# A change to a kernel

A Trainium2 kernel in raw Bass. Each change is traced through the code before it is run; then its result is given, and at the end why.

## The inputs

From the reference program:

~~~python
kernel_name = 'mk_flamingo_gated_d2_seqx_r8_c0b0f7'
~~~

The reference program's inputs, by name, type and shape:

~~~text
x: float32 [64, 64, 256]
ctx_512: float32 [64, 64, 64]
g_xattn: float32 [2]
g_ffn: float32 [2]
L0_ffn_gate_w: float32 [64, 256]
L0_ffn_gu_w: float32 [64, 128, 256]
L0_ffn_dp_w: float32 [64, 256, 64]
L0_ffn_sh_gate_w: float32 [64, 256]
L0_ffn_sh_up_w: float32 [64, 256]
L0_ffn_sh_down_w: float32 [256, 64]
L0_ffn_sh_gate1_w: float32 [1, 256]
L1_xattn_Wc: float32 [256, 256]
L1_xattn_bc: float32 [256]
L1_ffn_w_fc: float32 [1024, 256]
L1_ffn_w_proj: float32 [256, 1024]
~~~

## The kernel

This version passes the check below. Parts that the changes do not touch are left out, as marked.

~~~python
import numpy as np
import concourse.bass as bass
from concourse import mybir
ALU = mybir.AluOpType
ACT = mybir.ActivationFunctionType
AX = mybir.AxisListType
F32 = mybir.dt.float32
F16 = mybir.dt.float16
BF16 = mybir.dt.bfloat16
I32 = mybir.dt.int32
RMAX = bass.bass_isa.ReduceOp.max
P = 128
B, S, H = 64, 64, 256
C = 64
NT = B * S // P
G = 4
E, I = 64, 64
# ... lines 18 to 21 left out
KT = H // P
FF = 1024
NF = FF // P
PW = KT * 2 * P + H
SMW = 4 * 64
EW = 3 * H
SW = KT * P + H
EX1 = E + 1
XW = 2 * H
NHALF = 2
HT = NT // NHALF
HTOK = HT * P
TILES = 192
GT = 4
NG = TILES // GT
NRAW = 3
QT = 4
NQ = NT // QT
NB = NQ // NHALF
NSENT = 2
FRESH = {3: 0, 4: 3}
ALONE = 3
NYA = 4
FIRST_ADD = NG + 4
RS = HTOK + P
XROWS = E * RS + P
YROWS = TILES * P
EPS = 1e-5
FP8_MAX = 448.0
GRID = float(2 ** 20)
FLOOR = 1.5 * 2.0 ** 14
# ... lines 53 to 58 stand in the diff
FD = 4
LAST = NT + 2
LAYERS = ((8, 8), (4, 16))
def const_columns():
    at, out = 0, {}
    for name, width in (("ident", P), ("ones0", 4 * 8), ("ones1", 2 * 4)):
        out[name] = (at, width)
        at += width
    return out, at
def attention_table():
    cols, width = const_columns()
    t = np.zeros((P, width), np.float32)
    r = np.arange(P)[:, None]
    def put(name, block):
        a, w = cols[name]
        t[:, a:a + w] = block.reshape(P, w)
    put("ident", np.eye(P))
    for layer, (nk, d) in enumerate(LAYERS):
        pair = np.arange(nk // 2)[None, :, None]
        head = 2 * pair + (r[:, :, None] >= S)
        put(f"ones{layer}", np.arange(nk)[None, None, :] == head)
# ... lines 80 to 86 stand in the diff
def route_table():
    cols, width = route_columns()
    t = np.zeros((P, width), np.float32)
    r = np.arange(P)[:, None]
    def put(name, block):
        a, w = cols[name]
        t[:, a:a + w] = block
    put("tri", (r < np.arange(P)[None, :]) * 1.0)
    put("ones", np.ones((P, P)))
    put("ident", np.eye(P))
# ... lines 97 to 102 stand in the diff
    at, out = 0, {}
    for name, width in (("tix", TILES), ("t128", TILES), ("thr", HT), ("ebase", 1)):
        out[name] = (at, at + width)
        at += width
    return out, at
def tile_table():
    cols, width = tile_columns()
    t = np.zeros((P, width), np.float32)
    def put(name, block):
        a, z = cols[name]
        t[:, a:z] = block
    put("tix", np.arange(TILES)[None, :])
    put("t128", np.arange(TILES)[None, :] * P + P)
    put("thr", np.arange(HT)[None, :] * P)
    put("ebase", np.minimum(np.arange(P), E - 1)[:, None] * RS + P)
    return t
def mask_table():
    r, out = np.arange(P)[:, None], []
    for nk, d in LAYERS:
        k = np.arange(nk)[None, :]
        own = (r % C) // d == k
        signed = np.where(r < C, r // d == k, -1.0 * (r - C == k))
        out += [np.repeat(m.astype(np.float16), S, axis=1) for m in (own, signed)]
    return np.ascontiguousarray(np.concatenate(out, axis=1)).view(np.float32)
def const_table():
    routes = np.ascontiguousarray(route_table().astype(np.float16)).view(np.float32)
    return np.concatenate([attention_table(), routes, tile_table(), mask_table()], axis=1)
# ... lines 130 to 158 left out
def flamingo_block(nc, x_in, ctx, ctxT, gates, consts, wpairs, wsmall, wshdown, wc_in, bc_in, wfc_in, wproj_in, out):
    sb = lambda name, shape, dt=F32: nc.alloc_sbuf_tensor(name, shape, dt)
    sem = nc.alloc_semaphore
# ... lines 162 to 180 left out
    arena = sb("arena", [P, arena_bytes // 4])
    used = [0]
    def carve(shape, dt=F32):
        n = int(np.prod(shape))
        size = 4 if dt in (F32, I32) else 2
        a = used[0]
        used[0] += -(-n * size // 64) * 16
        assert used[0] <= arena_bytes // 4 - NT * 8, used[0] * 4
        v = arena[:, a:a + -(-n * size // 4)]
        if dt != F32:
            v = v.bitcast(dt)
        if len(shape) == 2:
            v = v.rearrange("p (a b) -> p a b", b=shape[1])
        if len(shape) == 3:
            v = v.rearrange("p (a b c) -> p a b c", b=shape[1], c=shape[2])
        if len(shape) == 4:
            v = v.rearrange("p (a b c d) -> p a b c d", b=shape[1], c=shape[2], d=shape[3])
        return v
    W8 = arena[:, arena_bytes // 4 - NT * 8:].rearrange("p (t k) -> p t k", k=8)
    W0 = C + 8
    KM = carve([2 * 8 * S], F16)
    VD = [carve([2, 4 * W0]) for _ in range(2)]
    lasting = used[0]
    XG = [carve([G, C + W0]) for _ in range(2)]
    after_xg = used[0]
    Q1 = [carve([G, P], F16) for _ in range(2)]
    Q2 = [carve([G, P], F16) for _ in range(2)]
    KD1 = [carve([2, 8 * S], F16) for _ in range(2)]
    KD2 = [carve([2, 8 * S], F16) for _ in range(2)]
    EX = [carve([512]) for _ in range(4)]
    PVS = carve([G, P])
    RC = carve([G, 8])
    ON = [carve([H]) for _ in range(2)]
    ont_at = used[0]
    stage = [(carve([2 * KT, 2, I]), carve([2, H])) for _ in range(2)]
    used[0] = ont_at
    ONT = [carve([KT, P]) for _ in range(2)]
    XD = [carve([H]) for _ in range(2)]
    rcols, RCW = route_columns()
    tcols, TCW = tile_columns()
    used[0] = 0
    TAB = carve([NHALF, 2, TILES], I32)
    late_row = carve([HT, 8], I32)
    gap_at = used[0]
# ... lines 225 to 232 stand in the diff
    mv0, ve0, rs0 = (AM[:, a:a + QT * c].rearrange("p (t c) -> p t c", c=c) for a, c in ((0, 2), (8, 1), (12, 1)))
    own_mr = AM[:, :].rearrange("p (t c) -> p t c", c=2)
    kept = V[:, :, :].rearrange("p b c -> p (b c)")
    kept16 = kept.bitcast(F16)
    in_kept = [kept16[:, QT * XW * n:QT * XW * (n + 1)].rearrange("p (i w) -> p i w", i=QT) for n in range(4)]
    in_stage = arena[:, ont_at:ont_at + QT * XW // 2].bitcast(F16).rearrange("p (i w) -> p i w", i=QT)
    tiles_c = arena[:, ont_at:ont_at + TCW]
    ROW = [in_kept[0], in_kept[1], in_stage, in_kept[0]] + in_kept
    P1 = [arena[:, ont_at + QT * XW // 2:ont_at + QT * XW // 2 + HT * E].rearrange("p (t e) -> p t e", e=E), carve([HT, E])]
    ver_own = carve([HT, 1])
    rows_at = used[0]
    XN = carve([QT, H])
    XT = carve([2 * KT, QT * P], F16)
    LG = carve([QT, E + 1])
    v8, p8 = carve([QT, 8]), carve([QT, 8])
    nv, su, ri = (carve([QT, 1]) for _ in range(3))
    th, sg = ([carve([QT, 1]) for _ in range(2)] for _ in range(2))
    quarter = carve([1])
    MR, EXL = carve([QT, E]), carve([QT, E])
    MK, MS = carve([QT, E], F16), carve([E])
    SUM = [carve([E], F16) for _ in range(2)]
    INN = carve([QT * P])
    SIH, SIL = carve([QT * P], F16), carve([QT * P], F16)
# ... lines 256 to 262 stand in the diff
    RO = carve([NHALF, TILES])
# ... lines 264 to 281 stand in the diff
    R, HS = ([carve([CH]) for _ in range(4)] for _ in range(2))
    CC, UU = ([carve([CH], BF16) for _ in range(4)] for _ in range(2))
    U8 = [carve([NF - FD, CH], BF16) for _ in range(2)]
    assert used[0] <= 4 * 4 * CH
    used[0] = 4 * 4 * CH
    YO = [carve([2 * H]) for _ in range(2)]
# ... lines 288 to 292 left out
    WP = fr[:, 10240:10240 + NF * H]
    wc = fr[:, 22528:23040].rearrange("p (k h) -> p k h", k=KT)
    MINE = [[a[:, 8 * H * n:8 * H * (n + 1)].rearrange("p (k h) -> p k h", k=8) for n in range(2)] for a in (kept, fr[:, 18432:22528])]
# ... lines 296 to 300 left out
    WP8 = hb[:, 10240:10240 + NF * H].rearrange("p (f h) -> p f h", f=NF)
# ... lines 302 to 307 left out
    ident = cv("ident")
    tpb = [bank[n].bitcast(F16)[:, 0:4 * KT * P].rearrange("p (i n t) -> p i n t", i=2, n=2 * KT) for n in range(2)]
    gub = [bank[2 + n] for n in range(2)]
    yb = [[bank[4 + 2 * n + m].rearrange("p (q h) -> p q h", q=2) for m in range(2)] for n in range(2)]
    def tcv(name):
        a, z = tcols[name]
        return tiles_c[:, a:z]
# ... lines 315 to 321 stand in the diff
    sent = [sem(f"sent{i}") for i in range(NSENT)]
    d_fill = sem("d_fill")
    d_ys = [sem(f"d_ys{i}") for i in range(2)]
    d_x, d_kt, d_ctx = ([sem(f"{n}{part}") for part in range(parts)] for n, parts in (("d_x", 3), ("d_kt", 2), ("d_ctx", 2)))
    FIRST = ((0, 8), (8, B))
    PIECES = (FIRST[0],) + tuple((8 + 14 * n, 22 + 14 * n) for n in range(4))
    d_wf = sem("d_wf")
    stored = [sem(f"stored{i}") for i in range(2)]
    kt_hi, kv_ready, tanh_done = sem("kt_hi"), sem("kv_ready"), sem("tanh_done")
    whi_done, wlo_done = sem("whi_done"), sem("wlo_done")
    half_set = sem("half_set")
    side_v = side_s = sem("side")
    lnames = ("stats", "mv", "ve", "rs", "out")
    LNA = {n: sem("ln_" + n) for n in lnames}
    LND = {n: sem("lnd_" + n) for n in lnames}
# ... lines 337 to 340 left out
    A = [{n: sem(f"{n}{layer}") for n in names if layer or n not in later} for layer in range(2)]
# ... lines 342 to 346 left out
    def gu_view(t, at):
        return RW[:, bass.ds(2 * t, 2), at:at + KT * P].rearrange("p e (m i) -> p e m i", i=I)
    def tile_x(t):
        return x[:, bass.ds(t, 1), :].rearrange("p a h -> p (a h)") if not known(t) else x[:, t, :]
    def span(layer, part):
        return (HT * part, HT * (part + 1)) if layer == 0 else (0, NT)
    def attention_shape(layer):
        nk, d = LAYERS[layer]
        return nk, d, nk // 2, C + nk, G * nk * S // 512, nk // 4
    rnames = ("hi", "lo", "tp", "xt", "lg", "top", "ex", "inner", "place", "rk", "small", "split", "gu", "sth", "sih", "sih2", "sdn",
              "xadd", "cn", "table", "est")
# ... lines 358 to 368 stand in the diff
        return len(INNER_STEPS) * b + INNER_STEPS.index(step) + 1
    def place_at(step, b):
        return len(PLACE) * b + PLACE.index(step) + 1
    mnames = ("xd", "gu", "sl", "cb", "in", "ih", "ih2", "il", "dn", "ye", "ya")
    M = {n: sem("m_" + n) for n in mnames}
    NGG = NHALF * NG
# ... lines 375 to 377 left out
    F = {n: sem("f_" + n) for n in fnames}
    with nc.Block() as block:
# ... lines 380 to 383 left out
        def scattered(eng, count):
            for i in range(NSENT):
                eng.wait_ge(sent[i], 16 * 8 // NSENT * count)
        @block.sync
        def _(sp):
            sp.dma_start(cst[:, :], consts[:, 0:CW]).then_inc(d_small, 16)
            sp.dma_start(KM.bitcast(F32), masks(0)).then_inc(d_small, 16)
            sp.dma_start(x[:, 0:4, :], xv[:, 0:4, :]).then_inc(d_x[0], 16)
            for n, g in enumerate(gates):
                sp.dma_start(gate[:, 2 * n:2 * n + 2], g.rearrange("(a d) -> a d", a=1).to_broadcast([P, 2])).then_inc(d_small, 16)
            def keys(part):
                b0, b1 = FIRST[part]
                for half in range(2):
                    sp.dma_start(KF[half * C:(half + 1) * C, b0 * S:b1 * S], ctxT[:, b0 * S:b1 * S]).then_inc(d_kt[part], 16)
            def values(part):
                b0, b1 = FIRST[part]
                for half in range(2):
# ... lines 401 to 413 stand in the diff
            sp.dma_start(x[:, 12:NT, :], xv[:, 12:NT, :]).then_inc(d_x[2], 16)
            sp.wait_ge(half_set, 3)
            def pads(n):
                e0, e1 = E * n // (NPAIR - 2), E * (n + 1) // (NPAIR - 2)
                for h in range(NHALF):
                    pad = xs[h][0:E * RS, :].rearrange("(e r) w -> r e w", r=RS)[0:P]
                    sp.dma_start(pad[:, e0:e1, :], ZERO.unsqueeze(1).to_broadcast([P, e1 - e0, H])).then_inc(d_fill, 16)
# ... lines 421 to 430 stand in the diff
                sp.dma_start(smf.rearrange("p k w -> p (k w)"), wsmall).then_inc(d_route, 16)
            route_constants(0)
            for half in range(2):
                sp.dma_start(shared[half * I:(half + 1) * I, :], wshdown).then_inc(d_route, 16)
            sp.wait_ge(d_route, 16 * 4)
            for n in range(NPAIR - 2):
                pads(n)
            route_constants(1)
# ... lines 439 to 445 stand in the diff
                for half in range(2):
                    sp.dma_start(V[half * S:(half + 1) * S, n * 8:n * 8 + 8, :], ctx[n * 8:n * 8 + 8].rearrange("b t c -> t b c")).then_inc(d_ctx[n > 0], 16)
            def rows(g):
                h, a = g // NG, g % NG * GT
                _, v = nc.values_load_multi_w_load_instructions(TAB[0:1, h, 1, a:a + GT], engines=[sp.engine], min_val=0, max_val=XROWS - P,
                                                                skip_runtime_bounds_check_because="the table's rows all lie inside")
                return v
            def fetch(g):
                v = rows(g)
                if g >= NRAW:
                    sp.wait_ge(R_["tp"], TURNS + 2 * (g - NRAW + 1))
                for q in range(GT):
                    sp.dma_start(RAW[g % NRAW][:, q, :].bitcast(F32), xs[g // NG][bass.ds(v[q], P), :]).then_inc(d_xr[g % 4], 16)
            def store(g):
                sp.wait_ge(M["ye"], g + 1)
                sp.wait_ge(M["ya"], g + 1)
                a = g % NG * GT * P
                sp.dma_start(ys[g // NG][a:a + GT * P, :].rearrange("(p q) h -> p q h", q=GT), YS[g % 2]).then_inc(d_ys[g % 2], 16)
            for g in range(3):
                fetch(g)
            for g in range(NGG + 1):
                if g + 3 == NG:
                    scattered(sp, NT)
# ... lines 469 to 480 left out
            sp.dma_start(KM[:, 0:2 * 4 * S].bitcast(F32), masks(1)).then_inc(d_late, 16)
            sp.dma_start(WF, wfc_in).then_inc(d_wf, 16)
            sp.dma_start(WP, wproj_in).then_inc(d_wf, 16)
            sp.dma_start(wc, wc_in).then_inc(d_late, 16)
            sp.dma_start(bc, bc_in.rearrange("(a d) -> a d", a=1)).then_inc(d_late, 16)
            with sp.Fori(0, NCH) as c:
                for i in range(2):
                    sp.wait_ge(F["y_done"], 2 * c + i + 1)
                    stand_alone(sp, side_s)
                    sp.dma_start(ov[:, bass.ds(c * TPC + 2 * i, 2), :], YO[i].rearrange("p (a h) -> p a h", h=H)).then_inc(stored[i], 16)
# ... lines 491 to 493 left out
        def _(pool):
# ... lines 495 to 504 left out
            def rstd(slots, mean_var, shifted, dst, l, n, count):
                pool.tensor_tensor(shifted[:, slots, :], mean_var[:, slots, 1:2], epsilon[:, :].unsqueeze(1).to_broadcast([P, count, 1]), ALU.add).then_inc(l["ve"], 1)
                pool.wait_ge(l["ve"], n)
                pool.tensor_tensor(dst[:, slots, :], shifted[:, slots, :], neghalf[:, :].unsqueeze(1).to_broadcast([P, count, 1]), ALU.pow).then_inc(l["rs"], count)
            def attention(layer, a):
                nk, d, npair, w, _, _ = attention_shape(layer)
                ones = cv(f"ones{layer}")
                if layer == 0:
                    pool.wait_ge(d_small, 16 * 4)
# ... lines 514 to 520 left out
                for j in range(2):
                    for b in range(2):
                        pool.tensor_copy(VD[j][:, b, 0:npair * w].rearrange("p (n w) -> p n w", w=w)[:, :, C:w],
                                         ones.rearrange("p (n k) -> p n k", k=nk)).then_inc(a["vd_set"], 1)
                def step(t, j):
# ... lines 526 to 537 left out
                    if layer == 0 and inside(t, 0, HT):
                        for n in (2 * t, 2 * t + 1):
                            pool.wait_ge(whi_done, 2 * n + 2)
                            pool.tensor_tensor(gu_view(n, SW), stage[n % 2][0].rearrange("p m e i -> p e m i"), gu_view(n, 0), ALU.subtract).then_inc(wlo_done, 1)
                            pool.wait_ge(wlo_done, 2 * n + 1)
                            stand_alone(pool, side_v)
                            pool.tensor_tensor(RW[I:P, 2 * n:2 * n + 2, KT * P:SW], stage[n % 2][1][I:P],
                                               RW[I:P, 2 * n:2 * n + 2, KT * P:SW], ALU.subtract).then_inc(wlo_done, 1)
                            pool.wait_ge(wlo_done, 2 * n + 2)
# ... lines 547 to 557 left out
            def gather(n):
# ... lines 559 to 563 left out
                pool.indirect_dma_start(MINE[t // HT][t % 2][:, k, :], None, ys[t // HT],
                                        bass.IndirectOffsetOnAxis(ap=idx[:, t, k:k + 1], axis=0)).then_inc(d_ya[n % NYA], 16)
            attention(0, A[0])
            for part in range(NHALF):
# ... lines 568 to 570 left out
                for b in range(1, ALONE):
                    own = slice(QT * b, QT * (b + 1))
                    pool.wait_ge(LNA["mv"], seen + QT * (b + 1))
                    deviations(*(v[:, own, :] for v in (mvr, ver, rsr)), QT)
                for t in range(HT * part, HT * (part + 1)):
                    b, i = t // QT, t % QT
                    if t == HT * part + 2:
                        own = slice(QT * ALONE, HT)
# ... lines 579 to 583 left out
                    pool.wait_ge(R_["place"], place_at("index", b))
                    for n in range(t * 8, t * 8 + 8):
                        if n >= NSENT:
                            pool.wait_ge(sent[n % NSENT], 16 * (n // NSENT))
                        pool.indirect_dma_start(xs[part], bass.IndirectOffsetOnAxis(ap=at_row[part][:, t % HT, n % 8:n % 8 + 1], axis=0), ROW[b][:, i, :].bitcast(F32), None).then_inc(sent[n % NSENT], 16)
# ... lines 589 to 595 left out
            for c in range(1, NCH):
# ... lines 597 to 599 left out
                pool.tensor_tensor(ux, ux, cx, ALU.add).then_inc(F["u_done"], 1)
                pool.wait_ge(F["u_done"], c + 1)
                pool.tensor_tensor(X8[:, :, c * CH:(c + 1) * CH], ux.rearrange("p (k t) -> p k t", k=KT),
                                   cx.rearrange("p (k t) -> p k t", k=KT), ALU.subtract).then_inc(F["x8_ready"], 1)
        @block.scalar
        def _(act):
# ... lines 606 to 611 left out
            act.wait_ge(d_small, 16 * 4)
# ... lines 613 to 618 left out
            def attention(layer, a, part=0):
# ... lines 620 to 622 left out
                def blocks(v, half):
                    at = v[half * S:(half + 1) * S, 0, half * d:(half + 1) * d]
                    return bass.AP(at.tensor, at.offset, [list(at.ap[0]), [4 * W0, 2], [w + 2 * d, npair], [1, d]])
# ... lines 626 to 628 left out
                def exps(t, j, u):
                    n = t * 2 * nsc + u
                    back = 4 // (2 * nsc)
                    if past(t, back):
                        act.wait_ge(a["pv_ready"], t - back + 1)
                    act.wait_ge(a["sc_ready"], n + 1)
# ... lines 635 to 644 stand in the diff
                    if within(t):
                        for u in range(nsc):
                            exps(t, j, u)
                    if layer == 0 and part == 0 and within(t):
                        high_weights(2 * t)
                    if within(t):
# ... lines 651 to 662 left out
                    if layer == 1 and within(t - 1):
                        act.wait_ge(a["ont_ready"], t)
                        act.copy(ONT[1 - j], bank[7][:, 0:H].rearrange("p (k t) -> p k t", k=KT)).then_inc(a["onts_ready"], 1)
# ... lines 666 to 671 left out
                    if within(t + 2):
# ... lines 673 to 678 left out
                        for half in range(2):
                            act.copy(blocks(VD[j], half), V[half * S:(half + 1) * S, bass.ds((t + 2) * 2, 2), :]
                                     .rearrange("p b (n r) -> p b n r", r=2 * d)[:, :, :, half * d:(half + 1) * d]).then_inc(a["vd_ready"], 1)
                    if layer == 0 and known(t) and -1 <= t < 3:
                        high_keys(t + 2)
                    if layer == 1 and within(t - 3):
                        act.wait_ge(F["tp_ready"], t - 2)
                        act.copy(XF[:, :, bass.ds((t - 3) * P, P)], bank[0][:, 0:H].rearrange("p (k t) -> p k t", k=KT)).then_inc(F["xf_ready"], 1)
# ... lines 687 to 693 left out
            def high(b):
                act.wait_ge(LNA["out"], HT * (b // NB + 1) + QT * (b + 1))
                if b in FRESH:
                    scattered(act, QT * (FRESH[b] + 1))
                act.copy(ROW[b][:, :, 0:H], XN).then_inc(R_["hi"], 1)
# ... lines 699 to 706 left out
            def shared_gate(b):
# ... lines 708 to 710 left out
                act.activation(INN[0:I], bank[5][0:I, :], ACT.Tanh, scale=0.5).then_inc(R_["sth"], 1)
            def exps_of(b):
                act.wait_ge(R_["top"], top_at("negated", b))
                if b >= 1:
                    act.wait_ge(R_["place"], place_at("weighted", b - 1))
                for i in range(QT):
                    mm = act.activation(EXL[:, i, :], LG[:, i, 0:E], ACT.Exp, bias=nv[:, i, :])
                mm.then_inc(R_["ex"], 1)
                if b >= 2:
                    act.wait_ge(R_["inner"], inner_at("gain", b - 2))
                act.activation(th[b % 2], LG[:, :, E:E + 1], ACT.Tanh, scale=0.5).then_inc(R_["ex"], 1)
            def shared_high(b):
# ... lines 723 to 725 left out
                act.copy(SIH[0:I], INN[0:I]).then_inc(R_["sih"], 1)
            for part in range(NHALF):
                first, end = NB * part, NB * (part + 1)
# ... lines 729 to 731 left out
                if part == 0:
                    act.wait_ge(d_route, 16 * 4)
                    act.copy(RW[:, E, 0:KT * P].rearrange("p (k w) -> p k w", k=KT), smf[:, :, E:E + 2 * I]).then_inc(R_["split"], 1)
                    act.copy(RW[:, E, KT * P:SW], shared).then_inc(R_["split"], 1)
                turned(first)
                for s in range(first + 1, end + 1):
                    if s < end:
                        high(s)
                    shared_gate(s - 1)
                    exps_of(s - 1)
                    if s < end:
                        turned(s)
                    shared_high(s - 1)
            def turned_rows(g):
                act.wait_ge(R_["tp"], TURNS + 2 * g + 1)
                if g >= 2:
                    act.wait_ge(M["gu"], (g - 2) * GT + 2)
                act.copy(XTP[g % 2][:, :, 0:2 * P].rearrange("p n (i t) -> p n i t", i=2), tpb[0].rearrange("p i n t -> p n i t")).then_inc(R_["xt"], 1)
            turned_rows(0)
            for g in range(NGG + 1):
                j = g % 2
                if g + 1 < NGG:
                    turned_rows(g + 1)
                if g < NGG:
                    act.wait_ge(M["gu"], (g + 1) * GT)
                    if g >= 2:
                        act.wait_ge(M["in"], g - 1)
                    act.activation(SL[j], gub[j][0:I, :], ACT.Silu).then_inc(M["sl"], 1)
# ... lines 760 to 762 left out
                    act.copy(IH[j][0:I], IN[j].rearrange("p (q t) -> p q t", q=GT)).then_inc(M["ih"], 1)
# ... lines 764 to 797 left out
        def _(dve):
            def low_keys(n):
                b0, b1 = PIECES[n]
                dve.wait_ge(kt_hi, n + 1)
                dve.tensor_tensor(KL[0:C, b0:b1, :].rearrange("p b t -> p (b t)"), KF[0:C, b0 * S:b1 * S],
                                  KH[0:C, b0:b1, :].rearrange("p b t -> p (b t)"), ALU.subtract).then_inc(kv_ready, 1)
# ... lines 804 to 809 left out
            def norm(j, dst, src, done):
# ... lines 811 to 813 left out
                dve.tensor_scalar(dst[-1], src, mean, dev, ALU.subtract, ALU.mult).then_inc(done, 1)
            def rooted(t):
                return min(t + 4, NT) + min(max(t - 2, 0), NT)
            def everywhere(dst, n, turns, done):
                dve.wait_ge(F["amx"], turns)
                dve.tensor_reduce(dst, bank[7][:, 0:n * P].rearrange("p (n t) -> p n t", n=n), AX.X, ALU.max).then_inc(done, 1)
            def biggest(dst, src, done):
                dve.tensor_reduce(dst, src, AX.X, ALU.max, apply_absolute_value=True).then_inc(done, 1)
# ... lines 822 to 835 left out
            def quantise(src, inv, cc, uu, n, kind):
# ... lines 837 to 839 left out
                dve.scalar_tensor_tensor(uu, src, inv, cc, ALU.mult, ALU.add).then_inc(F[kind + "u_done"], 1)
            def weight_rounding(n):
                part = slice((n % 2) * 2 * CH, (n % 2 + 1) * 2 * CH)
                src = (WF, WP)[n // 2][:, part]
                dst = (WF8, WP8)[n // 2].rearrange("p k f -> p (k f)")[:, part]
                quantise(src, FS[:, 12 + n // 2:13 + n // 2], CW8[n % 2], UW8[n % 2], n, "w")
                dve.wait_ge(F["wu_done"], n + 1)
                dve.tensor_tensor(dst, UW8[n % 2], CW8[n % 2], ALU.subtract).then_inc(F["w8_ready"], 1)
            def attention(layer, a, part=0):
# ... lines 849 to 853 left out
                if layer == 0 and part == 1:
                    dve.wait_ge(R_["sdn"], NB)
                    dve.wait_ge(R_["sih"], NB)
# ... lines 857 to 860 left out
                else:
                    dve.wait_ge(d_late, 16 * 3)
                def diagonal(t, dst, keys, n, done):
                    m = KM[:, n * nk * S:(n + 1) * nk * S].rearrange("p (k t) -> p k t", k=nk)
                    dve.tensor_tensor(dst[:, :, 0:nk * S].rearrange("p b (k t) -> p b k t", k=nk),
                                      keys[:, bass.ds(t * 2, 2), :].unsqueeze(2).to_broadcast([P, 2, nk, S]),
                                      m.unsqueeze(1).to_broadcast([P, 2, nk, S]), ALU.mult).then_inc(done, 1)
                def heads(ap):
                    return ap.rearrange("p (k g d) -> p g k d", g=G, d=d)
                def maxima(t, j, u):
                    n = t * nmx + u + 1
                    dve.wait_ge(a["mx_ready"], n)
                    dve.tensor_reduce(XG[j][:, u * gpu:(u + 1) * gpu, 2 * C:C + w],
                                      bank[2 + u % 2][:, :].rearrange("p (g k t) -> p g k t", g=gpu, t=S),
                                      AX.X, ALU.max).then_inc(a["mx_done"], 1)
# ... lines 876 to 878 left out
                def step(t, j):
# ... lines 880 to 927 left out
                    if within(t - 1) and layer == 0:
                        dve.wait_ge(a["on_ready"], t)
                        dve.scalar_tensor_tensor(tile_x(t - 1), ON[1 - j], tg[:, 0:1], tile_x(t - 1), ALU.mult, ALU.add).then_inc(a["x_done"], 1)
                    if within(t + 2):
                        dve.wait_ge(a["q_hi"], t + 3)
                        dve.tensor_tensor(Q1[j][C:P], bank[0][C:P, :].rearrange("p (g s) -> p g s", g=G),
                                          Q1[j][C:P], ALU.subtract).then_inc(a["q_ready"], 1)
# ... lines 935 to 948 left out
                    if within(t - 1) and layer == 1:
                        dve.wait_ge(a["y_ready"], t)
                        dve.scalar_tensor_tensor(tile_x(t - 1), bank[1][:, 0:H], tg[:, 1:2], tile_x(t - 1), ALU.mult, ALU.add).then_inc(a["x_done"], 1)
# ... lines 952 to 976 left out
            def add(n, end):
                if 0 <= n < end:
# ... lines 979 to 982 left out
                    dve.scalar_tensor_tensor(tile_x(t), MINE[t // HT][t % 2][:, k, :], W8[:, t, k:k + 1], tile_x(t), ALU.mult, ALU.add).then_inc(M["cb"], 1)
# ... lines 984 to 986 left out
            def normalise(b):
                if b >= 1:
                    dve.wait_ge(R_["lo"], b)
                part, own = b // NB, b % NB > 0
                dve.wait_ge(LNA["rs"], HT * (2 * part + 1) + QT * (b % NB + 1))
# ... lines 992 to 995 left out
            def low(b):
                dve.wait_ge(R_["hi"], b + 1)
                dve.tensor_tensor(ROW[b][:, :, H:2 * H], XN, ROW[b][:, :, 0:H], ALU.subtract).then_inc(R_["lo"], 1)
            def shared_inner(b):
                dve.wait_ge(R_["sth"], b + 1)
                dve.scalar_tensor_tensor(INN[0:I], INN[0:I], 1.0, bank[5][0:I, :], ALU.add, ALU.mult).then_inc(R_["inner"], 1)
                dve.wait_ge(R_["inner"], inner_at("gate", b))
                dve.tensor_tensor(INN[0:I], bank[5][I:P, :], INN[0:I], ALU.mult).then_inc(R_["inner"], 1)
            def shared_low(b):
# ... lines 1005 to 1007 left out
                dve.tensor_copy(SIH[I:P], SIH[0:I]).then_inc(R_["sih2"], 1)
                dve.tensor_tensor(SIL[0:I], INN[0:I], SIH[0:I], ALU.subtract).then_inc(R_["inner"], 1)
            def shared_gain(b):
                dve.wait_ge(R_["ex"], 2 * b + 2)
                dve.tensor_scalar(sg[b % 2], th[b % 2], 1.0, quarter, ALU.add, ALU.mult).then_inc(R_["inner"], 1)
# ... lines 1013 to 1021 left out
            def top(b):
                dve.wait_ge(R_["lg"], b + 1)
                if b >= 1:
                    dve.wait_ge(R_["ex"], 2 * b)
                dve.tensor_copy(LG, bank[2 + b % 2][:, 0:QT * (E + 1)].rearrange("p (i e) -> p i e", i=QT)).then_inc(R_["top"], 1)
# ... lines 1027 to 1032 left out
                for i in range(QT):
                    mm = dve.match_replace(MR[:, i, :], v8[:, i, :], LG[:, i, 0:E], -3.0e38)
# ... lines 1035 to 1038 left out
                dve.tensor_tensor(MK, MR, LG[:, :, 0:E], ALU.not_equal).then_inc(R_["top"], 1)
                dve.wait_ge(R_["top"], top_at("mask", b))
                dve.tensor_reduce(MS, MK.rearrange("p i e -> p e i"), AX.X, ALU.add).then_inc(R_["top"], 1)
                dve.wait_ge(R_["top"], top_at("spread", b))
                dve.tensor_tensor(SUM[1 - b % 2], before(b), MS, ALU.add).then_inc(R_["top"], 1)
            def places(b):
# ... lines 1045 to 1048 left out
                part, t0 = b // NB, QT * (b % NB)
                own = P1[part][:, t0:t0 + QT, :]
                dve.scalar_tensor_tensor(own, bank[4][:, 0:QT * E].rearrange("p (i e) -> p i e", i=QT), 1.0, MK, ALU.add, ALU.mult).then_inc(R_["place"], 1)
                dve.wait_ge(R_["place"], place_at("position", b))
                for i in range(QT):
                    mm = dve.max(p8[:, i, :], P1[part][:, t0 + i, :])
                mm.then_inc(R_["place"], 1)
                dve.wait_ge(R_["place"], place_at("first8", b))
                dve.tensor_scalar(at_row[part][:, t0:t0 + QT, :], p8, -1.0, None, ALU.add).then_inc(R_["place"], 1)
            def weights(b):
                dve.wait_ge(R_["ex"], 2 * b + 1)
# ... lines 1060 to 1080 stand in the diff
                attention(0, A[0], part)
                dve.wait_ge(A[0]["x_done"], HT * (part + 1))
                normalise(first)
                dve.wait_ge(d_route, 16 * (4 + 2 * part))
                row_stat(HT * part + QT)
                row_stat(HT * part + QT + 1)
                low(first)
                dve.tensor_copy(small_h[:, :, 0:E], smf[:, :, 0:E]).then_inc(R_["small"], 1)
                dve.tensor_copy(small_h[:, :, E:E + 1], smf[:, :, E + 2 * I:E + 2 * I + 1]).then_inc(R_["small"], 1)
                dve.wait_ge(R_["small"], 5 * part + 2)
                dve.tensor_tensor(small_l[:, :, 0:E], smf[:, :, 0:E], small_h[:, :, 0:E], ALU.subtract).then_inc(R_["small"], 1)
                dve.tensor_tensor(small_l[:, :, E:E + 1], smf[:, :, E + 2 * I:E + 2 * I + 1], small_h[:, :, E:E + 1], ALU.subtract).then_inc(R_["small"], 1)
                dve.tensor_scalar(quarter, tg[:, 2:3], 0.25, None, ALU.mult).then_inc(R_["small"], 1)
                if part == 0:
                    dve.wait_ge(R_["split"], 2)
                    dve.tensor_tensor(RW[:, E, SW:EW].rearrange("p (k w) -> p k w", k=KT), smf[:, :, E:E + 2 * I],
                                      RW[:, E, 0:KT * P].rearrange("p (k w) -> p k w", k=KT), ALU.subtract).then_inc(R_["split"], 1)
                    dve.tensor_tensor(RW[I:P, E, KT * P:SW], shared[I:P], RW[I:P, E, KT * P:SW], ALU.subtract).then_inc(R_["split"], 1)
                dve.memset(SIL[I:P], 0.0)
# ... lines 1100 to 1128 left out
            dve.wait_ge(d_route, 16 * 7)
            dve.tensor_tensor(cnt[0:E], cnt[0:E], tcv("ebase")[0:E].to_broadcast([E, NHALF]), ALU.subtract).then_inc(R_["cn"], 1)
# ... lines 1131 to 1134 left out
            dve.tensor_reduce(ntw[0:E], GTC[0:E], AX.X, ALU.add).then_inc(R_["table"], 1)
            dve.wait_ge(R_["table"], NHALF + 1)
            dve.tensor_copy(ntf[0:E], ntw[0:E]).then_inc(R_["table"], 1)
            dve.tensor_scalar(ntf128[0:E], ntw[0:E], float(P), None, ALU.mult).then_inc(R_["table"], 1)
            dve.scalar_tensor_tensor(padf[0:E], ntw[0:E], float(P), cnt[0:E], ALU.mult, ALU.subtract).then_inc(R_["table"], 1)
            dve.wait_ge(R_["est"], 1)
            dve.tensor_copy(endc[0:E], bank[4][0:E, 0:NHALF]).then_inc(R_["table"], 1)
            dve.tensor_tensor(OFF, bank[5][:, 0:NHALF * E].rearrange("p (h e) -> p h e", h=NHALF), rcv("base").unsqueeze(1).to_broadcast([P, NHALF, E]),
                              ALU.subtract).then_inc(R_["table"], 1)
            dve.wait_ge(R_["table"], NHALF + 5)
            dve.tensor_tensor(offc[0:E], endc[0:E], ntw[0:E], ALU.subtract).then_inc(R_["table"], 1)
# ... lines 1146 to 1151 left out
            dve.tensor_tensor(OH[0:E], AB[0:E], AT[0:E], ALU.subtract).then_inc(R_["table"], 1)
            dve.wait_ge(R_["est"], 3)
            for h in range(NHALF):
                dve.scalar_tensor_tensor(RO[0:1, h, :], bank[7][0:1, h * TILES:(h + 1) * TILES], -1.0, tcv("t128")[0:1], ALU.mult, ALU.add).then_inc(R_["table"], 1)
            est = bank[6][0:1, 0:NHALF * TILES].rearrange("p (h n) -> p h n", h=NHALF)
            dve.tensor_scalar(TAB[0:1, :, 0, :], est, float(E - 1), None, ALU.min).then_inc(R_["table"], 1)
            dve.wait_ge(R_["table"], 4 * NHALF + 9)
            dve.scalar_tensor_tensor(RO[0:1], est, float(RS), RO[0:1], ALU.mult, ALU.add).then_inc(R_["table"], 1)
            dve.wait_ge(R_["table"], 4 * NHALF + 10)
            dve.tensor_scalar(TAB[0:1, :, 1, :], RO[0:1], float(E * RS), None, ALU.min).then_inc(R_["table"], 1)
            for h in range(NHALF):
                own = P1[h]
                dve.scalar_tensor_tensor(own, OFF[:, h:h + 1, :].to_broadcast([P, HT, E]), float(P), own, ALU.mult, ALU.add).then_inc(R_["table"], 1)
            dve.wait_ge(R_["table"], 5 * NHALF + 11)
            for t in range(NT):
                dve.max(P8[:, t, :], P1[t // HT][:, t % HT, :]).then_inc(R_["table"], 1)
            dve.wait_ge(R_["table"], MAXED)
            dve.tensor_scalar(TILE_OF, P8, 1.0 / P, -0.5 - 0.5 / P, ALU.mult, ALU.add).then_inc(R_["table"], 1)
            dve.tensor_scalar(GROUP_OF, P8, 0.25 / P, -0.5 - 0.125 / P, ALU.mult, ALU.add).then_inc(R_["table"], 1)
            dve.wait_ge(R_["table"], MAXED + 1)
            dve.tensor_scalar(TILE_OF, TILE_OF, WHOLE, None, ALU.add).then_inc(R_["table"], 1)
            dve.wait_ge(R_["table"], MAXED + 2)
            dve.tensor_scalar(GROUP_OF, GROUP_OF, WHOLE, None, ALU.add).then_inc(R_["table"], 1)
            dve.wait_ge(R_["table"], MAXED + 3)
            dve.tensor_scalar(TILE_OF, TILE_OF, WHOLE, None, ALU.subtract).then_inc(R_["table"], 1)
            dve.wait_ge(R_["table"], MAXED + 4)
            dve.tensor_scalar(GROUP_OF, GROUP_OF, WHOLE, None, ALU.subtract).then_inc(R_["table"], 1)
            dve.wait_ge(R_["table"], MAXED + 5)
            dve.scalar_tensor_tensor(TILE_OF, TILE_OF, (1.0 - P * GT) / GT, P8, ALU.mult, ALU.add).then_inc(R_["table"], 1)
            dve.wait_ge(R_["table"], MAXED + 7)
            dve.scalar_tensor_tensor(GROUP_OF, GROUP_OF, P - 1.0, TILE_OF, ALU.mult, ALU.add).then_inc(R_["table"], 1)
            dve.wait_ge(R_["table"], MAXED + 8)
            dve.wait_ge(d_fill, FILLS)
            dve.tensor_scalar(idx[:, :, :], GROUP_OF, float(GT), -float(GT), ALU.mult, ALU.add).then_inc(R_["table"], 1)
            dve.wait_ge(R_["table"], TABLE_DONE)
            for j in range(2):
                dve.memset(IL[j][I:P], 0.0)
            def turned_rows(g):
                dve.wait_ge(R_["tp"], TURNS + 2 * g + 2)
                if g >= 2:
                    dve.wait_ge(M["gu"], (g - 1) * GT)
                dve.tensor_copy(XTP[g % 2][:, :, 2 * P:4 * P].rearrange("p n (i t) -> p n i t", i=2), tpb[1].rearrange("p i n t -> p n i t")).then_inc(M["xd"], 1)
            turned_rows(0)
            for g in range(NGG + 1):
# ... lines 1196 to 1199 left out
                if g < NGG:
# ... lines 1201 to 1204 left out
                    dve.tensor_tensor(IN[j], gub[j][I:P, :], SL[j], ALU.mult).then_inc(M["in"], 1)
# ... lines 1206 to 1213 left out
                if g < NGG:
# ... lines 1215 to 1217 left out
                    dve.tensor_copy(IH[j][I:P], IH[j][0:I]).then_inc(M["ih2"], 1)
# ... lines 1219 to 1289 left out
        def _(pe):
            def attention(layer, a, part=0):
# ... lines 1292 to 1406 left out
                if layer == 1:
                    pe.wait_ge(d_late, 16 * 3)
# ... lines 1409 to 1424 left out
            def ranks(b):
                pe.wait_ge(R_["top"], top_at("sum", b))
                if b >= 1:
                    pe.wait_ge(R_["place"], place_at("position", b - 1))
# ... lines 1429 to 1444 left out
            def logits(b):
                pe.wait_ge(R_["xt"], 2 * b + 2)
                if b % NB == 0:
                    pe.wait_ge(R_["small"], 5 * (b // NB + 1))
# ... lines 1449 to 1473 left out
            for part in range(NHALF):
# ... lines 1475 to 1477 left out
                pe.wait_ge(d_route, 16 * (4 + 2 * part))
# ... lines 1479 to 1488 left out
            pe.wait_ge(R_["place"], place_at("position", NQ - 1))
            pe.matmul(bank[4][0:E, 0:NHALF], rcv("upto")[0:E, :], ntf[0:E], start=True, stop=True)
            for h in range(NHALF):
                o = bank[5][:, h * E:(h + 1) * E]
                pe.matmul(o, ntf[0:E, h:h + 1].to_broadcast([E, P]), rcv("below")[0:E, :], start=True, stop=False)
                mm = pe.matmul(o, padf[0:E, h:h + 1].to_broadcast([E, P]), rcv("part")[0:E, :], start=False, stop=True)
            mm.then_inc(R_["est"], 1)
            pe.wait_ge(R_["table"], 3 * NHALF + 8)
            pe.wait_ge(R_["xadd"], NQ)
            pe.matmul(bank[6][0:1, 0:NHALF * TILES], rcv("ones")[0:E, 0:1], AT[0:E].rearrange("p h n -> p (h n)"), start=True, stop=True).then_inc(R_["est"], 1)
            for h in range(NHALF):
                o = bank[7][0:1, h * TILES:(h + 1) * TILES]
# ... lines 1501 to 1507 stand in the diff
                                                                skip_runtime_bounds_check_because="the table holds 0 to E - 1 alone")
                return v
            def turn_rows(g, q):
                m, i = q // 2, q % 2
                if q == 0:
                    pe.wait_ge(d_xr[g % 4], 16 * GT * (g // 4 + 1))
# ... lines 1514 to 1517 left out
                for n in range(2 * KT):
                    mm = pe.transpose(tpb[m][:, i, n, :], RAW[g % NRAW][:, q, n * P:(n + 1) * P], rcv("ident"))
                if i == 1:
                    mm.then_inc(R_["tp"], 1)
            def gate_up(g, q, v):
# ... lines 1523 to 1529 left out
                wx = RW[:, bass.ds(v[q], 1), :].rearrange("p a w -> p (a w)")
                split(gub[j][:, q * P:(q + 1) * P], lambda a, w, k: wx[:, w * SW + k * P:w * SW + (k + 1) * P],
                      lambda a, w, k: XTP[j][:, a * KT + k, q * P:(q + 1) * P]).then_inc(M["gu"], 1)
# ... lines 1533 to 1561 left out
            def spread(src):
                pe.transpose(bank[7][:, 0:P], src.to_broadcast([P, P]), ident).then_inc(F["amx"], 1)
# ... lines 1564 to 1657 left out
~~~

## The check

Each version is built for the chip and then run in the instruction-level simulator with its race detector on. The run must end, and the outputs must be finite and agree with the reference within bounds. A version can fail by a data race, a semaphore race, a deadlock, NaN or inf, wrong values, a read of memory that it has not written, or a refusal by the build. The simulator fills memory that was never written with NaN and refuses most reads of bytes that still belong to an earlier tile.

## Change 1, to the kernel above

~~~diff
--- before.py
+++ after.py
@@ -53,6 +53,7 @@
 SHORT_GRID = 17.0
 SHORT_FLOOR = 1.5 * 2.0 ** -2
 WHOLE = 1.5 * 2.0 ** 23
+FINE = 2.0 ** 16
 ROOT_MAX = FP8_MAX ** 0.5
 FGRP = 4
 NX = 4
@@ -80,7 +81,7 @@
     return t
 def route_columns():
     at, out = 0, {}
-    for name, width in (("tri", P), ("ones", P), ("ident", P), ("base", E), ("upto", E), ("below", E), ("part", E)):
+    for name, width in (("tri", P), ("ones", P), ("ident", P), ("base", E), ("upto", E), ("below", E), ("part", E), ("twice", E)):
         out[name] = (at, width)
         at += width
     return out, at
@@ -97,6 +98,7 @@
     put("base", np.broadcast_to(np.arange(E)[None, :] * (RS // P) + 1, (P, E)))
     put("below", (r < np.arange(E)[None, :]) * (r < E))
     put("upto", (r <= np.arange(E)[None, :]) * (r < E))
+    put("twice", np.broadcast_to(2.0 * np.arange(E)[None, :] + 2.0, (P, E)))
     put("part", (r == np.arange(E)[None, :]) / P)
     return t
 def tile_columns():
@@ -225,8 +227,10 @@
     used[0] = lasting
     RCST = carve([RCW], F16)
     after_table = used[0]
-    smf, shared = carve([KT, SMW]), carve([H])
+    smf = carve([KT, SMW])
+    k8, l8, e8 = (carve([QT, 8]) for _ in range(3))
     assert used[0] <= after_xg
+    shared = W8.rearrange("p t k -> p (t k)")
     used[0] = after_xg
     at_row = [arena[:, arena_bytes // 4 - HT * 8:].bitcast(I32).rearrange("p (t k) -> p t k", k=8), late_row]
     mvr, ver, rsr = carve([HT, 2]), carve([HT, 1]), carve([HT, 1])
@@ -256,7 +260,8 @@
     small_h, small_l = carve([KT, E + 1], F16), carve([KT, E + 1], F16)
     cnt = FS[:, 0:NHALF]
     ntw, endc, offc = (carve([NHALF]) for _ in range(3))
-    T8 = carve([8, E])
+    EM, REST = carve([QT, E]), carve([QT, E])
+    KEY = LG[:, :, 0:E]
     assert used[0] <= ont_at, (used[0] - ont_at) * 4
     used[0] = rows_at
     AT, AB, OH = (carve([NHALF, TILES], F16) for _ in range(3))
@@ -264,18 +269,23 @@
     GTC, ntf, ntf128, padf = carve([NHALF, HT]), carve([NHALF], F16), carve([NHALF], F16), carve([NHALF], F16)
     P8, TILE_OF, GROUP_OF = (carve([NT, 8]) for _ in range(3))
     OFF = carve([NHALF, E])
+    overlay_end = used[0]
     assert used[0] <= rows_at + 2048
     ZERO = idx[:, :, :].rearrange("p t k -> p (t k)").bitcast(F32)
     used[0] = gap_at
     IH, spare = [carve([GT, P], F16) for _ in range(2)], carve([GT, P], F16)
     assert used[0] <= lasting
+    used[0] = overlay_end
+    RAW = [carve([GT, XW], F16) for _ in range(NRAW)]
+    XTP = [carve([2 * KT, GT * P], F16)]
+    assert used[0] <= ont_at + QT * XW // 2
+    XTP.append(carve([2 * KT, GT * P], F16))
     used[0] = after_table
-    RAW = [carve([GT, XW], F16) for _ in range(NRAW)]
-    XTP = [carve([2 * KT, GT * P], F16) for _ in range(2)]
     INNER = [carve([GT * P]) for _ in range(2)]
     IN, SL = [v[0:I] for v in INNER], [v[I:P] for v in INNER]
     IL = [spare, carve([GT, P], F16)]
     YS = [carve([GT, H]) for _ in range(2)]
+    assert used[0] <= overlay_end
     xs = [nc.dram_tensor(f"xs{h}", (XROWS, XW // 2), F32, kind="Internal").ap() for h in range(NHALF)]
     ys = [nc.dram_tensor(f"ys{h}", (YROWS, H), F32, kind="Internal").ap() for h in range(NHALF)]
     used[0] = 0
@@ -315,7 +325,7 @@
     def rcv(name):
         a, w = rcols[name]
         return RCST[:, a:a + w]
-    d_small, d_late, d_w, d_route = (sem(n) for n in ("d_small", "d_late", "d_w", "d_route"))
+    d_small, d_late, d_route = (sem(n) for n in ("d_small", "d_late", "d_route"))
     d_stage = [sem(f"d_stage{n}") for n in range(2)]
     d_xr = [sem(f"d_xr{i}") for i in range(4)]
     d_ya = [sem(f"d_ya{i}") for i in range(NYA)]
@@ -358,11 +368,12 @@
     R_ = {n: sem("r_" + n) for n in rnames}
     MAXED = 5 * NHALF + 11 + NT
     TABLE_DONE = MAXED + 9
+    TAB_DONE = 4 * NHALF + 11
     TOP = ("copy", "top", "negated", "replaced", "mask", "spread", "sum")
     TURNS = 2 * NQ
     INNER_STEPS = ("gate", "product", "low", "gain")
-    PLACE = ("position", "first8", "index", "weighted", "total", "inverse", "same0", "own0", "sum0", "same1", "own1", "sum1",
-             "same2", "own2", "sum2", "same3", "own3", "sum3", "weight")
+    PLACE = ("position", "first8", "index", "weighted", "total", "masked", "inverse", "key", "back", "key8", "rest", "fine", "fine8",
+             "half", "whole", "twice", "own8", "rest8", "sum8", "weight")
     def top_at(step, b):
         return len(TOP) * b + TOP.index(step) + 1
     def inner_at(step, b):
@@ -401,13 +412,16 @@
                     sp.dma_start(V[half * S:(half + 1) * S, b0:b1, :], ctx[b0:b1].rearrange("b t c -> t b c")).then_inc(d_ctx[part], 16)
             keys(0)
             values(0)
-            def pair(n, dst, done):
-                sp.dma_start(dst[0].rearrange("p m e i -> p (m e i)"), wpairs[:, bass.ds(n, 1), 0:KT * 2 * P].rearrange("p a w -> p (a w)")).then_inc(done, 16)
-                for e in range(2):
-                    for half in range(2):
-                        sp.dma_start(dst[1][half * I:(half + 1) * I, e, :], wpairs[e * I:(e + 1) * I, bass.ds(n, 1), KT * 2 * P:PW].rearrange("p a w -> p (a w)")).then_inc(done, 16)
+            def pair(n):
+                if n >= 2:
+                    sp.wait_ge(wlo_done, 2 * (n - 2) + 1)
+                sp.dma_start(stage[n % 2][0].rearrange("p m e i -> p (m e i)"), wpairs[:, n, 0:KT * 2 * P]).then_inc(d_stage[n % 2], 16)
+                if n >= 2:
+                    sp.wait_ge(wlo_done, 2 * (n - 1))
+                for half in range(2):
+                    sp.dma_start(stage[n % 2][1][half * I:(half + 1) * I], wpairs[:, n, KT * 2 * P:PW].rearrange("(e p) w -> p e w", p=I)).then_inc(d_stage[n % 2], 16)
             for n in range(2):
-                pair(n, stage[n], d_stage[n])
+                pair(n)
             keys(1)
             sp.dma_start(x[:, 4:12, :], xv[:, 4:12, :]).then_inc(d_x[1], 16)
             values(1)
@@ -421,10 +435,7 @@
                     if n == 0:
                         sp.dma_start(xs[h][E * RS:E * RS + P, :], ZERO).then_inc(d_fill, 16)
             for n in range(2, NPAIR):
-                sp.wait_ge(wlo_done, 2 * (n - 1))
-                if n > 2:
-                    sp.wait_ge(d_w, 80 * (n - 2))
-                pair(n, stage[n % 2], d_w)
+                pair(n)
             def route_constants(part):
                 sp.wait_ge(A[0]["t2_ready"], HT * (part + 1))
                 sp.dma_start(RCST.bitcast(F32), consts[:, CW:CW + RCW // 2]).then_inc(d_route, 16)
@@ -439,7 +450,7 @@
             sp.wait_ge(d_route, 16 * 6)
             scattered(sp, QT * 3)
             sp.dma_start(tiles_c, consts[:, CW + RCW // 2:CW + RCW // 2 + TCW]).then_inc(d_route, 16)
-            sp.wait_ge(R_["table"], TABLE_DONE)
+            sp.wait_ge(R_["table"], TAB_DONE)
             sp.wait_ge(d_fill, FILLS)
             scattered(sp, HT)
             def again(n):
@@ -635,10 +646,7 @@
                     act.activation(EX[(u + (0 if nsc == 2 else 2 * j)) % 4], bank[4 + u % 2][:, :], ACT.Exp,
                                    scale=d ** -0.5).then_inc(a["ex_ready"], 1)
                 def high_weights(n):
-                    if n < 2:
-                        act.wait_ge(d_stage[n], 80)
-                    else:
-                        act.wait_ge(d_w, 80 * (n - 1))
+                    act.wait_ge(d_stage[n % 2], 48 * (n // 2 + 1))
                     act.copy(gu_view(n, 0), stage[n % 2][0].rearrange("p m e i -> p e m i")).then_inc(whi_done, 1)
                     act.copy(RW[:, 2 * n:2 * n + 2, KT * P:SW], stage[n % 2][1]).then_inc(whi_done, 1)
                 def step(t, j):
@@ -1060,21 +1068,39 @@
                 dve.tensor_tensor(MR, EXL, MK, ALU.mult).then_inc(R_["place"], 1)
                 dve.wait_ge(R_["place"], place_at("weighted", b))
                 dve.tensor_reduce(su, MR, AX.X, ALU.add).then_inc(R_["place"], 1)
+                dve.tensor_tensor(EM, MK, rcv("twice").unsqueeze(1).to_broadcast([P, QT, E]), ALU.mult).then_inc(R_["place"], 1)
                 dve.wait_ge(R_["place"], place_at("total", b))
                 dve.reciprocal(ri, su).then_inc(R_["place"], 1)
+                dve.wait_ge(R_["ex"], 2 * b + 2)
+                dve.wait_ge(R_["place"], place_at("masked", b))
+                dve.tensor_tensor(KEY, EM, MR, ALU.add).then_inc(R_["place"], 1)
+                dve.wait_ge(R_["place"], place_at("key", b))
+                dve.tensor_tensor(REST, KEY, EM, ALU.subtract).then_inc(R_["place"], 1)
                 for i in range(QT):
-                    t = QT * b + i
-                    dve.wait_ge(R_["place"], place_at("same%d" % i, b) - 1)
-                    if t == HT:
-                        scattered(dve, HT)
-                    dve.tensor_tensor(T8, P1[t // HT][:, t % HT, :].unsqueeze(1).to_broadcast([P, 8, E]), p8[:, i, :].unsqueeze(2).to_broadcast([P, 8, E]),
-                                      ALU.is_equal).then_inc(R_["place"], 1)
-                    dve.wait_ge(R_["place"], place_at("same%d" % i, b))
-                    dve.tensor_tensor(T8, T8, MR[:, i, :].unsqueeze(1).to_broadcast([P, 8, E]), ALU.mult).then_inc(R_["place"], 1)
-                    dve.wait_ge(R_["place"], place_at("own%d" % i, b))
-                    dve.tensor_reduce(W8[:, t, :], T8, AX.X, ALU.add).then_inc(R_["place"], 1)
-                dve.wait_ge(R_["place"], place_at("sum3", b))
+                    mm = dve.max(k8[:, i, :], KEY[:, i, :])
+                mm.then_inc(R_["place"], 1)
+                dve.wait_ge(R_["place"], place_at("back", b))
+                dve.tensor_tensor(REST, MR, REST, ALU.subtract).then_inc(R_["place"], 1)
+                dve.wait_ge(R_["place"], place_at("rest", b))
+                dve.scalar_tensor_tensor(REST, REST, FINE, EM, ALU.mult, ALU.add).then_inc(R_["place"], 1)
+                dve.wait_ge(R_["place"], place_at("fine", b))
+                for i in range(QT):
+                    mm = dve.max(l8[:, i, :], REST[:, i, :])
+                mm.then_inc(R_["place"], 1)
+                dve.tensor_scalar(e8, k8, 0.5, -0.25, ALU.mult, ALU.add).then_inc(R_["place"], 1)
+                dve.wait_ge(R_["place"], place_at("half", b))
+                dve.tensor_scalar(e8, e8, WHOLE, None, ALU.add).then_inc(R_["place"], 1)
+                dve.wait_ge(R_["place"], place_at("whole", b))
+                dve.tensor_scalar(e8, e8, WHOLE, 2.0, ALU.subtract, ALU.mult).then_inc(R_["place"], 1)
+                dve.wait_ge(R_["place"], place_at("twice", b))
+                dve.tensor_tensor(k8, k8, e8, ALU.subtract).then_inc(R_["place"], 1)
+                dve.tensor_tensor(l8, l8, e8, ALU.subtract).then_inc(R_["place"], 1)
+                if b == NB:
+                    scattered(dve, HT)
                 own = W8[:, QT * b:QT * (b + 1), :]
+                dve.wait_ge(R_["place"], place_at("rest8", b))
+                dve.scalar_tensor_tensor(own, l8, 1.0 / FINE, k8, ALU.mult, ALU.add).then_inc(R_["place"], 1)
+                dve.wait_ge(R_["place"], place_at("sum8", b))
                 dve.scalar_tensor_tensor(own, own, tg[:, 2:3], ri.to_broadcast([P, QT, 8]), ALU.mult, ALU.mult).then_inc(R_["place"], 1)
             for part in range(NHALF):
                 first, end = NB * part, NB * (part + 1)
@@ -1501,7 +1527,7 @@
                 pe.matmul(o, ntf128[0:E, h:h + 1], AT[0:E, h, :], start=True, stop=False)
                 mm = pe.matmul(o, padf[0:E, h:h + 1], OH[0:E, h, :], start=False, stop=True)
             mm.then_inc(R_["est"], 1)
-            pe.wait_ge(R_["table"], TABLE_DONE)
+            pe.wait_ge(R_["table"], TAB_DONE)
             def experts(g):
                 h, a = g // NG, g % NG * GT
                 _, v = nc.values_load_multi_w_load_instructions(TAB[0:1, h, 0, a:a + GT], engines=[pe.engine], min_val=0, max_val=E - 1,
~~~

### Trace

1. The hunks in order.
 - `FINE` is added.
 - A route column `twice` of width E is added, so RCW goes from 640 to 704 fp16.
 - `shared` becomes a view of `W8`; `k8, l8, e8` take its old place.
 - `T8` gives way to `EM, REST`; `KEY` views `LG`.
 - `RAW` and `XTP` move to `overlay_end`; `INNER`, `IL` and `YS` start at `after_table`.
 - `d_w` goes. `TAB_DONE` and a new `PLACE` list come in.
 - `pair` issues three DMAs on `d_stage`, with finer waits. SP waits for `TAB_DONE`.
 - `high_weights` waits for 48s.
 - `weights(b)` is rewritten, and PE waits for `TAB_DONE`.

2. Space, in fp32 words.
 - KM 512 + VD 1152 gives `lasting` 1664. XG 1088 gives `after_xg` 2752.
 - RCST 352 gives `after_table` 2016. `smf` 512 and three 32s reach 2624, below 2752.
 - Q1 512, Q2 512, KD1 1024, KD2 1024, EX 2048, PVS 512, RC 32 and ON 512 put `ont_at` at 8928.
 - From 2752, `mvr/ver/rsr` take 64, P1[1] 1024 and `ver_own` 16, so `rows_at` is 3856.
 - The row buffers up to `SIL` end at 8160, `small_h/l` at 8320, the three counts at 8368, and `EM, REST` at 8880, within 8928.
 - The overlay is AT/AB/OH 576, RO 384, GTC and three 16s 80, P8 and two 768, OFF 128: `overlay_end` is 5792, below 5904.
 - RAW ends at 8864, XTP[0] at 9888 (limit 9952), XTP[1] at 10912.
 - From 2016, INNER 1024, IL[1] 256 and YS 2048 end at 5344, below 5792. Every printed assert holds.

3. Does `pair` still bring the same bytes? `rearrange("(e p) w -> p e w", p=I)` sends source row e*64+p to partition p, slot e, as the old two loops did. It makes three DMAs of 16, so 48 per pair. `d_stage[n % 2], 48 * (n // 2 + 1)` gives 48 for n = 0 and 1, 96 for 2 and 3.
 Could a later pair's increments meet an earlier wait? Pair 2 issues only after `wlo_done` 1. That comes from Pool after `whi_done` 2, which ACT raises after its 48 wait. The Trainium skill warns of two DMAs in flight on one semaphore; here the earlier three are complete. The second stage half is overwritten only after `wlo_done` 2(n-1), when Pool has read it. Closed.

4. `shared` on `W8`: 32*8 = 256 words = H, so the shape fits. The DMA counts are RCST 16, smf 16, shared 32, which reach `d_route` 64 before ACT and DVE read. `at_row[0]` covers the upper half of W8 and is written by `places(0)`; W8 rows 0 to 3 are written by `weights(0)`. ACT's `act.copy(RW[:, E, KT * P:SW], shared)` is covered by DVE's `R_["split"], 2`. The DVE subtraction is earlier in the same DVE stream, and DVE's own wait for `position`, a later DVE increment, covers it before `places(0)` writes. Both readings stand under `if part == 0`, so nothing needs `shared` again. Closed.

5. `PLACE` counts: three steps in `places`, then weighted, total, masked, inverse, key, back, key8, rest, fine, fine8, half, whole, twice, own8, rest8, sum8, weight. The increments in the code come in that same order, 20 in all. Each reader waits for its writer: `e8` reads `k8` after the wait on `fine`, past `key8`; `l8 - e8` runs after `twice`, past `fine8`; the last multiply reads `ri` long after `inverse`. Closed.

6. `KEY` overwrites `LG`. ACT reads LG twice in `exps_of(b)`; the wait `R_["ex"], 2 * b + 2` covers both. Could `top(b + 1)` already have refilled LG? It writes the single `MR` and `MK` that `weights(b)` still reads, so it has to come later.
 Could the new wait hang? The second activation needs `gain` of b-2. ACT's `shared_high(b-1)` stands ahead of `exps_of(b)` and uses the `product` of b-1, which by the step count follows `gain` of b-2 on DVE. `weights(b)` already needed `ex` 2b+1, so the gain comes first. Closed, given that `shared_high` waits for its data (its lines are left out).

7. Values. KEY is 2(e+1)+w with w in (0, 1], so the eight maxima come by descending expert. Positions carry a base of e*RS with ranks below RS, so `p8` has the same order; for the later `P8`, `OFF` replaces that base by the tiles of the earlier experts, which keeps the order. At 128 the rounding step is 2^-16, so the remainder is at most 2^-17, and times 2^16 at most 0.5: keys 2 apart keep their order. `e8`: m + w/2 - 0.25 rounds to m through `WHOLE`. For m = 64, w = 1 it is 64.25, giving 64. Both subtractions are then small and exact enough. Unselected entries are 0, below the least key. `twice` up to 128 is exact in fp16. Closed.

8. `scattered(dve, HT)` moves to just before the first W8 write of b = 4, where `at_row[0]` would be overwritten. That order is kept.

9. `TAB_DONE` is 4*2+11 = 19. The wait on 18 precedes the write of `TAB[..., 1, :]`, whose increment makes 19, so both rows of TAB are ready. What still lives then? DVE goes on with P1, OFF, P8, TILE_OF, GROUP_OF and idx. OFF ends at 5792, where RAW starts. RAW lies over XT's tail to REST; `xadd` NQ is waited for by PE before `est` 2, and DVE's `est` 3 precedes 19, so those uses are over. `ntw` and `offc` have no later read printed. XTP[0], 8864 to 9888, covers `tiles_c`, last read for `t128` before 19, and stops below P1[0] at 9952. PE's gate bank 2 and transpose banks 0 and 1 no longer hold route data; the est banks 4 to 7 were read by step 18. Closed.

10. XTP[1], 9888 to 10912, lies over P1[0] (9952 to 10976), which DVE reads in `dve.max` after count 19. Who writes XTP[1] first? ACT's `turned_rows(1)`, after `R_["tp"]` TURNS+3, the first half of group 1's transposes. If PE runs those only after a `gate_up(0, q)` that waits for DVE's `M["xd"]`, the write follows TABLE_DONE, since DVE's `turned_rows(0)` stands after that wait. If PE transposes group 1's q = 0 and 1 with only `xt` of group 0 met, ACT could write while DVE reads. The waits in `turn_rows` and `gate_up` and the PE loop are left out, so this stays open.

11. INNER[1], IL[1] and YS lie over P1[1] and the overlay. SL[0] needs `M["gu"]` of all four tiles of group 0, two of which need `xd`, hence TABLE_DONE. The IL memset is DVE's own after TABLE_DONE. Closed.

12. `twice` and `k8` lie in XG's bytes, which part 1's attention reuses. DVE reads them before its own attention code. The printed writer of XG is DVE's maxima; other writers are left out.

13. Weighing: arithmetic, counts, space and stage traffic close. The riskiest access is ACT's first write of XTP[1] over P1[0]; the split placement keeps XTP[0] under P1[0] and fits an order in which group 1 follows DVE's `xd`. No fault is proved on the printed lines. The forecast is a pass, with a data race as the remaining risk.

Verdict before the run: it passes the check (chance of passing: 66 in 100).

### Result

The version failed with a data race.

~~~text
RaceCondition: Single-core race (core 0)
WRITE(arena) without proper synchronization with prior op READ(arena) which is DVE instruction #1004, but this WRITE is only synchronized with DVE instructions through #1001.
Prior Instruction I-10895 : DVE Max wait:S[r_table]>=21 out=[dt.float32@arena_set+4896:[[11232, 128], [1, 8]]] in=[dt.float32@arena_set+9952:[[11232, 128], [1, 64]]]  update:S[r_table]++1
Current Instruction I-7433 : ACT TensorCopy wait:S[r_tp]>=19 out=[dt.float16@arena_set+19776:[[22464, 128], [512, 4], [1, 256]]] in=[dt.float16@bank_set:[[8192, 128], [128, 4], [512, 2], [1, 128]]]  update:S[r_xt]++1
~~~

## Trying a fix

Step 10 names this fault. ACT's write at fp16 19776, word 9888, is `XTP[1]` after `r_tp` 19; DVE #1004 reads `P1[0]` at 9952 after `r_table` 21. `TAB_DONE` ordered only #1001. ACT must await `MAXED`, the last such read.

~~~diff
--- before.py
+++ after.py
@@ -752,4 +752,6 @@
                     shared_high(s - 1)
             def turned_rows(g):
+                if g == 1:
+                    act.wait_ge(R_["table"], MAXED)
                 act.wait_ge(R_["tp"], TURNS + 2 * g + 1)
                 if g >= 2:
~~~

Count `MAXED` is 53: all 32 `dve.max` reads and both earlier rewrites of `P1` are then complete before ACT touches `XTP[1]`. DVE reaches 53 from 19 with waits on its own table steps alone, so no cycle arises, and later increments follow DVE's own wait for 53. Space is unchanged. The remaining risk is another early access released by `TAB_DONE`, or a value fault behind the race; the printed overlaps show none. Chance of passing: 80 in 100.

The patched version passed the check.

The run confirms the missing order; no chip ran the patched version. The patch cures the fault. It gives up the overlap of ACT's group 1 copy with the reads; SP's fetches and PE's transposes keep the earlier count.

The cause's "ACT must await `MAXED`, the last such read" asks too much: the last read of `P1[0]` makes 21 + HT = 37. The 16 calls up to 53 read `P1[1]`. DVE's own `turned_rows(1)` already follows `TABLE_DONE`.

## Why change 1 failed

The rule is from the Trainium skill's architecture page: engines run in parallel and only semaphores order them. Before the change PE waited for `TABLE_DONE` (62) ahead of the transposes, and `XTP` stood behind `RAW`, which began at `after_table`, clear of `P1[0]`. On a chip `P8` could take overwritten positions; whether timing hides it is not run.

The trace in hindsight. Step 10 named the route, transposes of group 1 with only `xt` met. It then left it open, and step 13 counted the guess "fits an order in which group 1 follows DVE's `xd`" as a reason to pass.

The printed code leaned the other way. ACT calls `turned_rows(g + 1)` before `act.wait_ge(M["gu"], (g + 1) * GT)`, and `turned_rows(1)` skips its own `gu` wait because of `if g >= 2`. `R_["tp"]` rises once per half, after q = 1, and the first half, `tpb[0]`, is read by ACT in `turned_rows`, so nothing printed ties that half to DVE's `xd`. No hunk of change 1 added a wait for the new overlap, while the old one fell from 62 to 19.

Step 11 rests on `gu` needing `xd`. The waits of `gate_up` are not printed, but its tiles q = 2 and 3 read the part of `XTP` that DVE copies, so the step holds if `gate_up` waits for its data. The space figures of step 2 held.

To carry over. When a change lowers a wait to an earlier count or lays a new buffer over old data, list the reads and writes of the old data that come after the count waited for and, for each first write of the new buffer by another engine, find a chain of waits that reaches past them. An overlap with no such chain is a race. Where the lines that could hold the wait are left out, the point stays open, but it counts against a pass, and the printed waits around it show which way to lean.
